# A change to a kernel

A Trainium2 kernel in raw Bass. Each change is traced through the code before it is run; then its result is given, and at the end why.

## The inputs

From the reference program:

~~~python
kernel_name = 'mk_decoder_postln_d1_seqx_r4_15b2f5'
~~~

The reference program's inputs, by name, type and shape:

~~~text
x: float32 [16, 256, 256]
ctx_1024: float32 [16, 120, 256]
L0_attn_attention_mask: int32 [4, 1024]
L0_attn_Wq: float32 [256, 256]
L0_attn_bq: float32 [256]
L0_attn_Wqa: float32 [256, 256]
L0_attn_bqa: float32 [256]
L0_attn_Wk: float32 [256, 256]
L0_attn_bk: float32 [256]
L0_attn_Wka: float32 [256, 256]
L0_attn_bka: float32 [256]
L0_attn_Wv: float32 [256, 256]
L0_attn_bv: float32 [256]
L0_attn_gamma: float32 [256]
L0_attn_beta: float32 [256]
L0_xattn_w_sim: float32 [768]
L0_xattn_b_sim: float32 [1]
L0_xattn_W_qv: float32 [1024, 256]
L0_xattn_b_qv: float32 [256]
L0_ffn_ln1_g: float32 [256]
L0_ffn_ln1_b: float32 [256]
L0_ffn_ln2_g: float32 [256]
L0_ffn_ln2_b: float32 [256]
L0_ffn_Wq: float32 [256, 256]
L0_ffn_bq: float32 [256]
L0_ffn_Wk: float32 [256, 256]
L0_ffn_bk: float32 [256]
L0_ffn_Wv: float32 [256, 256]
L0_ffn_bv: float32 [256]
L0_ffn_Wo: float32 [256, 256]
L0_ffn_bo: float32 [256]
L0_ffn_Wr: float32 [256, 8]
L0_ffn_br: float32 [8]
L0_ffn_e_w1: float32 [8, 256, 1024]
L0_ffn_e_b1: float32 [8, 1024]
L0_ffn_e_w2: float32 [8, 1024, 256]
L0_ffn_e_b2: float32 [8, 256]
~~~

## The kernel

This version passes the check below. Parts that the changes do not touch are left out, as marked.

~~~python
from contextlib import ExitStack
import concourse.bass as bass
from concourse import mybir
F32 = mybir.dt.float32
F32R = mybir.dt.float32r
I32 = mybir.dt.int32
BF16 = mybir.dt.bfloat16
ALU = mybir.AluOpType
ACT = mybir.ActivationFunctionType
AX = mybir.AxisListType
P = 128
B, S, D = 16, 256, 256
T = B * S
NT = T // P
TB = 4
BLK = TB * P
NBLK = T // BLK
SB = BLK // S
KC = D // P
C = 120
H, HD = 16, 16
E, F = 8, 1024
FT = F // P
EPS = 1e-5
TE = 256
PAD = TE
CAP = T
SPARE = TB * E * P
COLS = ["bq", "bk", "gamma", "beta", "w1", "w2", "w3", "g1", "b1", "g2", "b2", "fbq", "fbk", "even", "odd"]
ROWS = {"bv": D, "bqa": D, "bka": D, "bqv": D, "fbv": D, "bo": D, "br": E, "bs": 1}
MATS = ["Wq", "Wqa", "Wk", "Wka", "Wv", "Wf0", "Wf1", "Wf2", "Wf3", "fWq", "fWk", "fWv", "fWo"]
class Count:
    def __init__(self, sem, per):
        self.sem, self.per = sem, per
    def at(self, it, k=None):
        return it * self.per + (self.per if k is None else k)
class Woven:
    def __init__(self, *parts):
        self.steps = (step for part in parts for step in part)
        self.next = next(self.steps, None)
    def through(self, step):
        while self.next is not None and self.next <= step:
            self.next = next(self.steps, None)
def decoder_kernel(nc, x, ctx_in, mats_in, cols_in, rows_in, wr_in, ident_in, tri_in, mask_in, lower_in,
                   slots_in, ids_in, unused_in, zeros_in, w1_in, w2_in, eb1_in, eb2_in, out):
    with ExitStack() as stack:
        def sb(name, shape, dt=F32):
            return stack.enter_context(nc.sbuf_tensor(name, shape, dt))
        def signal(name, per=1):
            return Count(stack.enter_context(nc.semaphore(name)), per)
        ps = stack.enter_context(nc.psum_tensor("ps", [P, 8, 512], F32))
        def pair(bank):
            return ps[:, bank:bank + 2, :].rearrange("p b (t d) -> p (b t) d", t=2)
        def wait_apart(eng, *waits):
            waits = [(sem, value if isinstance(value, int) else eng.to_reg(value)) for sem, value in waits]
            eng.wait_ge(c_loaded.sem, 16)
            for sem, value in waits:
                eng.wait_ge(sem, value)
        def tile_of(bank, t):
            return ps[:, bank + t // 2, (t % 2) * D:(t % 2 + 1) * D]
        h_rows = nc.dram_tensor("h_rows", (T + PAD, D), F32, kind="Internal").ap()
        r_rows = nc.dram_tensor("r_rows", (T + PAD, D), F32, kind="Internal").ap()
        lists = nc.dram_tensor("lists", (E * CAP + SPARE, 2), I32, kind="Internal").ap()
        cols = sb("cols_sb", [P, len(COLS), KC])
        ident = sb("ident_sb", [P, P])
# ... lines 66 to 70 left out
        eps_t = sb("eps_half", [P, TB])
        def load_expert(sp, e):
            sp.dma_start(raw[:, 0:KC * F].rearrange("p (k f) -> p k f", k=KC),
                         w1_in[bass.ds(e, 1)].rearrange("o (k p) f -> p (o k) f", p=P)).then_inc(w_in.sem, 16)
            sp.dma_start(raw[:, KC * F:].rearrange("p (f d) -> p f d", f=FT),
                         w2_in[bass.ds(e, 1)].rearrange("o (f p) d -> p (o f) d", p=P)).then_inc(w_in.sem, 16)
        with ExitStack() as front:
            def fb(name, shape, dt=F32):
                return front.enter_context(nc.sbuf_tensor(name, shape, dt))
            def fsig(name, per=1):
                return Count(front.enter_context(nc.semaphore(name)), per)
            mats = fb("mats_sb", [P, len(MATS), KC, D])
            rows = fb("rows_sb", [P, sum(ROWS.values())])
            wr = fb("wr_sb", [P, KC, E])
            identb = fb("identb", [P, P], BF16)
            tri = fb("tri_sb", [P, 3, P])
            mask = fb("mask_sb", [P, 2, S], BF16)
            eb2 = fb("expert_b2", [E, D])
            ones = fb("ones", [P, P])
            qscale = fb("qscale", [P, 2, KC])
            qbias = fb("qbias", [P, 2, KC])
            W = {n: mats[:, i] for i, n in enumerate(MATS)}
            col = {n: (lambda kc, i=i: cols[:, i, kc:kc + 1]) for i, n in enumerate(COLS)}
            row, at = {}, 0
            for n, w in ROWS.items():
                row[n] = rows[:, at:at + w]
                at += w
            def over_tiles(r, n=TB):
                w = r.shape[1]
                return r.rearrange("p (o d) -> p o d", o=1).to_broadcast([P, n, w])
# ... lines 101 to 125 left out
            AT = fb("AT", [C, BLK])
# ... lines 127 to 141 left out
            PT = fb("PT", [P, 3, 512])
# ... lines 143 to 177 left out
                def __init__(self, name, n):
                    self.parts = fb(name + "_parts", [P, TB, 6])
                    self.mv = fb(name + "_mean_var", [P, TB, 2])
                    self.ve = fb(name + "_var_eps", [P, TB])
                    self.rstd = fb(name + "_rstd", [P, TB])
                    self.stat_done = fsig(name + "_stat_done", n * TB)
                    self.mv_done = fsig(name + "_mv_done", n * TB)
                    self.ve_done = fsig(name + "_ve_done", n)
                    self.rstd_done = fsig(name + "_rstd_done", n)
                    self.out = fsig(name + "_out", n * TB)
# ... lines 188 to 194 left out
            HV = 2
# ... lines 196 to 251 left out
            G = sum(4 * (t % 2 + 1) for t in range(TB))
            BY_ACT = sum(4 for t in range(TB) if t % 2)
# ... lines 254 to 296 left out
            X, Y = 4, 6
            GATED, CROSS, END = 14, 39, 66
            SLOTS = 3 * (G + 2)
            def cross_step(slot):
                free = SLOTS - 8
                if slot < free:
                    return CROSS + (62 - CROSS) * (slot + 1) // free - 1
                return END if slot == SLOTS - 1 else min(62 + slot - free, END - 1)
            def blocks(eng, attention, behind, gated, cross):
                def one_pass(it, has_attention=True, has_behind=True, has_gated=True, has_cross=True):
                    at_x = Woven(*([behind(it - 1)] if has_behind else []) + ([gated(it + 2, has_behind)] if has_gated else []))
                    at_y = Woven(*[cross(it + 1)] if has_cross else [])
                    a, z = 0 if has_behind else GATED, CROSS if has_gated else GATED + 1
                    for slot, _ in enumerate(attention(it) if has_attention else no_attention(it)):
                        at_x.through(a + (z - a) * (slot + 1) // SLOTS - 1)
                        at_y.through(cross_step(slot))
                    at_x.through(END)
# ... lines 314 to 321 left out
            def no_attention(it):
                for _ in range(SLOTS):
                    yield
            def stats(eng, norm, b, n, src):
                per = norm.out.per
                for t in range(TB):
                    eng.bn_stats(norm.parts[:, t, :], src[:, t, :]).then_inc(norm.stat_done.sem, 1)
                for t in range(TB):
                    wait_apart(eng, (norm.stat_done.sem, b * per + n * TB + t + 1))
                    eng.bn_aggr(norm.mv[:, t, :], norm.parts[:, t, :]).then_inc(norm.mv_done.sem, 1)
                eng.wait_ge(norm.mv_done.sem, b * per + n * TB + TB)
                eng.tensor_scalar(norm.ve[:, :], norm.mv[:, :, 1], EPS, None, ALU.add).then_inc(norm.ve_done.sem, 1)
            def normalize(eng, norm, b, n, src, dst):
                eng.wait_ge(norm.rstd_done.sem, norm.rstd_done.at(b, n + 1))
                for t in range(TB):
                    eng.tensor_scalar(dst[:, t, :], src[:, t, :], norm.mv[:, t, 0:1], norm.rstd[:, t:t + 1],
                                      ALU.subtract, ALU.mult).then_inc(norm.out.sem, 1)
            PORTIONS = [(t, (h, h + 1, h + 8, h + 9), 1) if t % 2 == 0 else (t, (h, h + 1), 2)
                        for t in range(TB) for h in range(0, H // (2 - t % 2), 2)]
            LAST = {t: max(g for g in range(G) if PORTIONS[g][0] == t) for t in range(TB)}
            def by_act(g):
                return PORTIONS[g][2] == 2 and g % 2 == 1
            def in_sbuf(eng, it, g):
                n = sum(by_act(i) for i in range(g))
                if by_act(g):
                    eng.wait_ge(pT1_sb.sem, pT1_sb.at(it, n + 1))
                else:
                    eng.wait_ge(pT0_sb.sem, pT0_sb.at(it, g - n + 1))
            def evacuate(eng, it, g):
                eng.wait_ge(pT_ps.sem, pT_ps.at(it, g + 1))
                if g >= 3:
                    eng.wait_ge(pT_used.sem, pT_used.at(it, g - 2))
            @block.sync
            def _(sp):
                sp.dma_start(cols[:, :, :], cols_in).then_inc(c_loaded.sem, 16)
                sp.dma_start(xt[:, :, :], x[0:TB].rearrange("t p d -> p t d")).then_inc(x_in.sem, 16)
                sp.dma_start(rows[:, :], rows_in).then_inc(c_loaded.sem, 16)
                sp.dma_start(ident[:, :], ident_in).then_inc(c_loaded.sem, 16)
                sp.dma_start(tri[:, :, :], tri_in).then_inc(c_loaded.sem, 16)
                sp.dma_start(mask[:, :, :], mask_in).then_inc(c_loaded.sem, 16)
                for i in range(len(MATS)):
                    sp.dma_start(mats[:, i], mats_in[i].rearrange("(k p) n -> p k n", p=P)).then_inc(c_loaded.sem, 16)
                sp.dma_start(wr[:, :, :], wr_in.rearrange("(k p) n -> p k n", p=P)).then_inc(c_loaded.sem, 16)
                sp.dma_start(eb1[:, :, :], eb1_in).then_inc(c_loaded.sem, 16)
                sp.dma_start(eb2[:, :], eb2_in).then_inc(c_loaded.sem, 16)
                sp.dma_start(lower[:, :], lower_in).then_inc(c_loaded.sem, 16)
                sp.dma_start(slots[:, :, :], slots_in).then_inc(c_loaded.sem, 16)
                sp.dma_start(ids[:, :], ids_in).then_inc(c_loaded.sem, 16)
                sp.dma_start(lists[0:E * CAP, :], unused_in).then_inc(lists_set.sem, 16)
                sp.dma_start(h_rows[T:T + PAD, :], zeros_in).then_inc(lists_set.sem, 16)
                sp.dma_start(r_rows[T:T + PAD, :], zeros_in).then_inc(lists_set.sem, 16)
                sp.dma_start(ctx[:, :, :], ctx_in[0:SB].rearrange("b c d -> c b d")).then_inc(ctx_in_.sem, 16)
                def load_x(b):
                    sp.wait_ge(a_sum.sem, a_sum.at(b - 1))
                    sp.dma_start(xt[:, :, :], x[bass.ds(b * TB, TB)].rearrange("t p d -> p t d")).then_inc(x_in.sem, 16)
                def load_context(b):
                    sp.wait_ge(hq_ps.sem, hq_ps.at(b - 1))
                    sp.dma_start(ctx[:, :, :], ctx_in[bass.ds(b * SB, SB)].rearrange("b c d -> c b d")).then_inc(ctx_in_.sem, 16)
                def store_block(b):
                    rows_of = bass.ds(b * BLK, BLK)
                    sp.wait_ge(ln2.out.sem, ln2.out.at(b))
                    sp.dma_start(h_rows[rows_of, :].rearrange("(t p) d -> p t d", p=P), h2n[:, :, :]).then_inc(h_out.sem, 16)
                    sp.wait_ge(r_sb.sem, r_sb.at(b))
                    sp.dma_start(r_rows[rows_of, :].rearrange("(t p) d -> p t d", p=P), rt_[:, :, :]).then_inc(r_out.sem, 16)
                load_x(1)
                load_expert(sp, 0)
                for b in range(1, 3):
                    load_context(b)
                    load_x(b + 1)
                with sp.Fori(1, NBLK - 3) as it:
                    store_block(it - 1)
                    load_context(it + 2)
                    load_x(it + 3)
                store_block(NBLK - 4)
                load_context(NBLK - 1)
                for b in range(NBLK - 3, NBLK):
                    store_block(b)
                sp.wait_ge(lists_set.sem, 48)
                sp.wait_ge(h_out.sem, 16 * NBLK)
                sp.wait_ge(r_out.sem, 16 * NBLK)
            NLOAD = 5 + len(MATS) + 3 + 3
# ... lines 403 to 410 left out
                def root(norm, b, n):
                    pool.wait_ge(norm.ve_done.sem, norm.ve_done.at(b, n + 1))
                    pool.tensor_tensor(norm.rstd[:, :], norm.ve[:, :], eps_t[:, :], ALU.pow).then_inc(norm.rstd_done.sem, 1)
                def scatter(b, a, z):
                    for j in range(a, z):
                        pool.indirect_dma_start(lists, bass.IndirectOffsetOnAxis(dst[:, j:j + 1], 0), pairs[:, j, :], None)\
                            .then_inc(scattered.sem, 16)
                def keep(b):
                    pool.wait_ge(lnc.out.sem, lnc.out.at(b, TB))
                    if not (isinstance(b, int) and b == 0):
                        pool.wait_ge(acc_xa.sem, acc_xa.at(b - 1))
                    pool.tensor_tensor(xb[:, :, :], x2[:, :, :], over_tiles(row["bo"]), ALU.add).then_inc(kept.sem, 1)
                    pool.tensor_copy(xr[:, :, :], x2[:, :, :]).then_inc(kept.sem, 1)
# ... lines 424 to 456 left out
                def cross(b):
                    yield 39
                    pool.wait_ge(ln.out.sem, ln.out.at(b))
                    if not (isinstance(b, int) and b == 0):
                        pool.wait_ge(b_sum.sem, b_sum.at(b - 1))
                    pool.tensor_tensor(x1b[:, :, :], x1[:, :, :], over_tiles(row["bqv"]), ALU.add).then_inc(x1b_sb.sem, 1)
                    yield 55
                    root(lnc, b, 0)
                    yield 57
                    root(lnc, b, 1)
                blocks(pool, no_attention, behind, gated, cross)
            @block.scalar
            def _(act):
                act.wait_ge(c_loaded.sem, 16 * NLOAD)
                act.wait_ge(consts.sem, 8)
                def scaled(b, ready, bank, dst, scale, shift, done):
                    for kc in range(KC):
                        act.wait_ge(ready.sem, ready.at(b, kc + 1))
                        act.activation(dst[:, kc, :], ps[:, bank + kc, :], ACT.Identity, bias=col[shift](kc),
                                       scale=col[scale](kc)).then_inc(done.sem, 1)
                def shifted(b, ready, bank, dst, bias, done):
                    for mc in range(KC):
                        act.wait_ge(ready.sem, ready.at(b, mc + 1))
                        act.activation(dst[:, mc, :], ps[:, bank + mc, :], ACT.Identity, bias=col[bias](mc)).then_inc(done.sem, 1)
                def feature_exp(b, n):
                    act.wait_ge(lg_nm.sem, lg_nm.at(b, n + 1))
                    for t in range(TB):
                        act.activation(pt[:, t, :], lg[:, t, :], ACT.Exp, bias=nm[:, t:t + 1], scale=D ** -0.5,
                                       accum_out=sm[:, t:t + 1]).then_inc(p_sb.sem, 1)
                def gated(b, has_behind):
                    yield 17
                    scaled(b, hT_ps, X, hT, "gamma", "beta", hT_sb)
                    yield 19
                    shifted(b, q_ps, X, qT, "bq", qT_sb)
                    yield 21
                    shifted(b, k_ps, X, kT, "bk", kT_sb)
                    yield 26
                    feature_exp(b, 0)
                    yield 32
                    feature_exp(b, 1)
# ... lines 497 to 530 left out
                def attention(it):
                    for g in range(G + 2):
                        yield
                        if g < G:
                            t, heads, nb = PORTIONS[g]
                            L = P * nb
# ... lines 537 to 564 left out
            def _(dve):
                dve.wait_ge(c_loaded.sem, 16 * NLOAD)
                dve.memset(taken[:, :], 0.0).then_inc(consts.sem, 1)
                dve.tensor_copy(identb[:, :], ident[:, :]).then_inc(consts.sem, 1)
                for eo, n in enumerate(("even", "odd")):
                    i = COLS.index(n)
# ... lines 571 to 575 left out
                def feature_logits(b, n, bias):
                    for t in range(TB):
                        if t % 2 == 0:
                            wait_apart(dve, (lg_ps.sem, lg_ps.at(b, n * HV + t // 2 + 1)))
                        dve.tensor_tensor_reduce(lg[:, t, :], tile_of(X, t), row[bias], 1.0, -3.0e38, ALU.add, ALU.max,
                                                 mx[:, t:t + 1]).then_inc(lg_sb.sem, 1)
                    dve.wait_ge(lg_sb.sem, lg_sb.at(b, n * TB + TB))
                    dve.tensor_scalar(nm[:, :], mx[:, :], -(D ** -0.5), None, ALU.mult).then_inc(lg_nm.sem, 1)
                def feature_weight(b, n):
                    dve.wait_ge(p_sb.sem, p_sb.at(b, n * TB + TB))
                    dve.reciprocal(rs[:, :], sm[:, :]).then_inc(p_rs.sem, 1)
                    dve.wait_ge(p_rs.sem, p_rs.at(b, n + 1))
                    for t in range(TB):
                        if t % 2 == 0:
                            dve.wait_ge(tok_ps.sem, tok_ps.at(b, n * HV + t // 2 + 1))
                        dve.scalar_tensor_tensor(wt[:, t, :], pt[:, t, :], rs[:, t:t + 1], tile_of(X, t),
                                                 ALU.mult, ALU.mult).then_inc(w_sb.sem, 1)
                def half(bank, i):
                    return ps[:, bank + i, :].rearrange("p (t d) -> p t d", t=2), slice(2 * i, 2 * i + 2)
                def values(b, ready, bank, dst, bias, done):
                    for i in range(HV):
                        dve.wait_ge(ready.sem, ready.at(b, i + 1))
                        v, ts = half(bank, i)
                        dve.tensor_tensor(dst[:, ts, :], v, over_tiles(row[bias], 2), ALU.add).then_inc(done.sem, 1)
# ... lines 600 to 633 left out
                def cross(b):
# ... lines 635 to 643 left out
                    dve.tensor_scalar(cnm[:, :], cmx[:, :], -1.0, None, ALU.mult).then_inc(sim_nm.sem, 1)
                    dve.scalar_tensor_tensor(bm[:, :], cmx[:, :], row["bs"], sim[:, :, C], ALU.add, ALU.add).then_inc(sim_nm.sem, 1)
                    yield 47
                    dve.wait_ge(bp_sb.sem, bp_sb.at(b))
# ... lines 648 to 693 left out
                def attention(it):
                    for g in range(G + 2):
                        if g < G:
# ... lines 697 to 700 left out
                            dve.wait_ge(s_mx.sem, s_mx.at(it, g + 1))
                            dve.tensor_scalar(nm4[:, g % 2, 0:len(heads)], mx4[:, g % 2, 0:len(heads)], -1.0, None, ALU.mult).then_inc(s_nm.sem, 1)
                        yield
                        if 1 <= g <= G and not by_act(g - 1):
# ... lines 705 to 720 left out
                def behind(b):
# ... lines 722 to 766 left out
                    dve.tensor_tensor(dst[:, :], d3[:, :], slots[:, 0, :], ALU.add).then_inc(listed.sem, 1)
                    dve.tensor_copy(pairs[:, :, 1].bitcast(F32), rw[:, :, :].rearrange("p t e -> p (t e)")).then_inc(listed.sem, 1)
                    dve.tensor_copy(pairs[:, :, 0].rearrange("p (t e) -> p t e", t=TB),
                                    ids[:, :].rearrange("p (t o) -> p t o", o=1).to_broadcast([P, TB, E])).then_inc(listed.sem, 1)
                    dve.wait_ge(listed.sem, listed.at(b, 3))
                    dve.tensor_scalar(ids[:, :], ids[:, :], float(BLK), None, ALU.add).then_inc(listed.sem, 1)
# ... lines 773 to 779 left out
                dve.wait_ge(pos_sb.sem, pos_sb.at(NBLK - 1))
                dve.tensor_scalar(ci[:, 0, :], taken[0:1, :], float(TE - 1), None, ALU.add).then_inc(counted.sem, 1)
                dve.wait_ge(counted.sem, 1)
                dve.tensor_scalar(ci[:, 1, :], ci[:, 0, :], TE.bit_length() - 1, None, ALU.logical_shift_right).then_inc(counted.sem, 1)
                dve.wait_ge(counted.sem, 2)
                dve.tensor_scalar(cf[:, 0, :], ci[:, 1, :], 2.0, None, ALU.max).then_inc(counted.sem, 1)
# ... lines 786 to 792 left out
            def _(pe):
# ... lines 794 to 796 left out
                def to_features(src, bank, done, kcs=range(KC)):
                    for kc in kcs:
                        for t in range(TB):
                            ins = pe.transpose(ps[:, bank + kc, t * P:(t + 1) * P], src[:, t, kc * P:(kc + 1) * P], ident[:, :])
                        ins.then_inc(done.sem, 1)
                def to_tokens(b, src, done, free, n):
                    for i in range(HV):
                        pe.wait_ge(free.sem, free.at(b, n * TB + 2 * i + 2))
                        for t in (2 * i, 2 * i + 1):
                            for kc in range(KC):
                                ins = pe.transpose(tile_of(X, t)[:, kc * P:(kc + 1) * P], src[:, kc, t * P:(t + 1) * P], ident[:, :])
                        ins.then_inc(done.sem, 1)
                def weight_rows(b, w, src, bank, done, free=None):
                    for mc in range(KC):
                        if free:
                            pe.wait_ge(free.sem, free.at(b, free.per // KC * (mc + 1)))
                        for kc in range(KC):
                            ins = pe.matmul(ps[:, bank + mc, :], w[:, kc, mc * P:(mc + 1) * P], src[:, kc, :],
                                            start=(kc == 0), stop=(kc == KC - 1))
                        ins.then_inc(done.sem, 1)
# ... lines 817 to 829 left out
                def gated(b, has_behind):
# ... lines 831 to 864 left out
                    for t in range(TB):
# ... lines 866 to 870 left out
                        else:
                            pe.matmul(o, tri[:, 1, :], wt[:, t - 1, :], start=True, stop=False)
                            pe.matmul(o, tri[:, 2, :], wt[:, t, :], start=False, stop=True).then_inc(pk_ps.sem, 1)
                def cross(b):
                    yield 39
# ... lines 876 to 896 left out
                            ins = pe.matmul(ps[:, Y, t * P + C:t * P + C + 1], x1T[:, kc, tok], col["w1"](kc),
                                            start=(kc == 0), stop=(kc == KC - 1))
                    ins.then_inc(sim_ps.sem, 1)
                    yield 46
                    pe.wait_ge(sim_nm.sem, sim_nm.at(b))
                    for t in range(TB):
                        ins = pe.matmul(ps[0:1, Y + 1, t * P:(t + 1) * P], bm[:, t:t + 1], ident[:, :], start=True, stop=True)
                    ins.then_inc(mrow_ps.sem, 1)
                    yield 48
                    pe.wait_ge(A_sb.sem, A_sb.at(b))
                    for t in range(TB):
                        ins = pe.transpose(ps[0:C, Y, t * P:(t + 1) * P], cw[:, t, :], ident[:, :])
                    ins.then_inc(AT_ps.sem, 1)
                    pe.wait_ge(g_sb.sem, g_sb.at(b))
                    pe.matmul(ps[:, Y + 1, 0:SB], ones[0:1, :], bg[:, :], start=True, stop=True).then_inc(g_ps.sem, 1)
                    yield 50
                    pe.wait_ge(AT_sb.sem, AT_sb.at(b))
# ... lines 914 to 941 left out
                    yield 65
                    token_rows(b, lambda t: [(chT, W["fWv"])], Y, sv_ps, skT_sb)
                def attention(it):
                    def scores(g):
                        t, heads, nb = PORTIONS[g]
                        b, L = t // 2, P * nb
                        if g == 0:
                            pe.wait_ge(qz_sb.sem, qz_sb.at(it))
                            pe.wait_ge(skT_sb.sem, skT_sb.at(it))
                        if g >= 2:
                            pe.wait_ge(s_p.sem, s_p.at(it, g - 1))
                        pe.matmul(ps[:, g % 2, :].rearrange("p (e k) -> p e k", k=L), identb[:, :],
                                  mask[:, 0:1, S - L:S].to_broadcast([P, len(heads), L]), start=True, stop=False, skip_group_check=True)
                        for h, head in enumerate(heads):
                            kc, row0 = head // 8, head % 8 // 2 * 2 * HD
                            rows_ = slice(row0, row0 + 2 * HD)
                            ins = pe.matmul(ps[:, g % 2, h * L:(h + 1) * L], qz[rows_, head % 2, kc, t * P:(t + 1) * P],
                                            skT[rows_, kc, b * S:b * S + L], start=False, stop=True, skip_group_check=True)
                        ins.then_inc(s_ps.sem, 1)
                    def turn(g):
                        pe.wait_ge(s_p.sem, s_p.at(it, g + 1))
                        if g:
                            in_sbuf(pe, it, g - 1)
                        for i in range(4):
                            ins = pe.transpose(ps[:, 2, i * P:(i + 1) * P], p2[:, g % 2, i * P:(i + 1) * P], ident[:, :])
                        ins.then_inc(pT_ps.sem, 1)
                    def weigh(g):
# ... lines 969 to 990 left out
                def behind(b):
# ... lines 992 to 1012 left out
                    for t in range(TB):
                        o = ps[:, X, t * E:(t + 1) * E]
                        for u in range(t):
                            pe.matmul(o, onesb[:, :], rm[:, u, :], start=(u == 0), stop=False)
                        pe.matmul(o, lower[:, :], rm[:, t, :], start=(t == 0), stop=True)
                    for t in range(TB):
                        ins = pe.matmul(ps[:, X, TB * E:TB * E + E], onesb[:, :], rm[:, t, :], start=(t == 0), stop=(t == TB - 1))
                    ins.then_inc(pos_ps.sem, 1)
                    yield 11
                    pe.wait_ge(rl_out.sem, rl_out.at(b))
                    for t in range(TB):
                        ins = pe.matmul(ps[0:E, X + 1, t * P:(t + 1) * P], rw[:, t, :], ident[:, :], start=True, stop=True)
                    ins.then_inc(wT_ps.sem, 1)
                    yield 13
                    pe.wait_ge(wT_sb.sem, wT_sb.at(b))
                    pe.wait_ge(pos_sb.sem, pos_sb.at(b))
                    for t in range(TB):
                        ins = pe.matmul(tile_of(X, t), wT[:, t * P:(t + 1) * P], eb2[:, :], start=True, stop=True)
                    ins.then_inc(mb_ps.sem, 1)
                blocks(pe, attention, behind, gated, cross)
        with ExitStack() as back:
            def bb(name, shape, dt=F32):
                return back.enter_context(nc.sbuf_tensor(name, shape, dt))
            def bsig(name, per=1):
                return Count(back.enter_context(nc.semaphore(name)), per)
            RING = 4
            NW = 8
            WC = (KC * F + FT * D) // NW
# ... lines 1041 to 1085 left out
            def w1_of(w, j):
                return w[:, j, 0:KC * F].rearrange("p (k f) -> p k f", k=KC)
            def w2_of(w, j):
                return w[:, j, KC * F:].rearrange("p (f d) -> p f d", f=FT)
            def experts(eng, run):
                with eng.Fori(0, E // 2 - 1) as half:
                    for j in range(2):
                        run(half * 2 + j, j, False)
                for j in range(2):
                    run(E - 2 + j, j, j == 1)
            def tiles_of(eng, e):
                mine = eng.value_load(tiles[0:1, 0, bass.ds(e, 1)], min_val=2, max_val=CAP // TE)
                before = eng.value_load(tiles[0:1, 1, bass.ds(e, 1)], min_val=0, max_val=E * CAP // TE)
                return mine, before
            def list_part(e, k):
                return lists[bass.ds(e * CAP + k * TE, TE), :].rearrange("(h p) c -> p h c", p=P)
            @block.sync
            def _(sp):
                sp.dma_start(lis[:, :, :], unused_in[0:TE, :].rearrange("(h p) c -> p h c", p=P)).then_inc(lis_in.sem, 16)
                sp.wait_ge(w_split_lo.sem, w_split_lo.at(0))
                load_expert(sp, 1)
                def expert(e, j, last):
                    mine, before = tiles_of(sp, e)
                    if not (last or isinstance(e, int)):
                        sp.wait_ge(w_split_lo.sem, w_split_lo.at(e + 1))
                        load_expert(sp, e + 2)
                    with sp.Fori(0, mine) as k:
                        sp.wait_ge(sc_done.sem, sc_done.at(before + k + 1))
                        sp.dma_start(lis[:, :, :], list_part(e, k)).then_inc(lis_in.sem, 16)
                experts(sp, expert)
                sp.wait_ge(all_scattered.sem, 1)
                for j in range(2):
                    sp.nop().then_inc(stored[j].sem, 16)
                with sp.Fori(0, NBLK // 2) as i:
                    for j in range(2):
                        sp.wait_ge(stored[j].sem, stored[j].at(i))
                        sp.dma_start(rt[:, j], r_rows[bass.ds(i * 2 * BLK + j * BLK, BLK), :].rearrange("(t p) d -> p t d", p=P)).then_inc(r_in[j].sem, 16)
                for j in range(2):
                    sp.wait_ge(stored[j].sem, 16 * NBLK // 2 + 16)
            @block.gpsimd
            def _(pool):
                pool.memset(y[:, :, :], 0.0).then_inc(y_sb.sem, 2)
                pool.nop().then_inc(T_ps.sem, 1)
                pool.wait_ge(y_sb.sem, 2)
                pool.wait_ge(lis_in.sem, 16)
                for h in range(2):
                    pool.indirect_dma_start(r_rows, bass.IndirectOffsetOnAxis(lis[:, h, 0:1], 0), y[:, h, :], None,
                                            compute_op=ALU.add).then_inc(sc_done.sem, 16)
                def load_rows(e, k, n):
                    wait_apart(pool, (T_ps.sem, T_ps.at(n)))
                    pool.dma_start(li[:, :, :], list_part(e, k)).then_inc(li_in.sem, 16)
                    wait_apart(pool, (li_in.sem, li_in.at(n)))
                    for h in range(2):
                        pool.indirect_dma_start(hg[:, h, :], None, h_rows, bass.IndirectOffsetOnAxis(li[:, h, 0:1], 0)).then_inc(hg_in.sem, 16)
                def add_rows(n):
                    wait_apart(pool, (y_sb.sem, y_sb.at(n)), (lis_in.sem, lis_in.at(n)), (sc_done.sem, sc_done.at(n)))
                    for h in range(2):
                        pool.indirect_dma_start(r_rows, bass.IndirectOffsetOnAxis(lis[:, h, 0:1], 0), y[:, h, :], None,
                                                compute_op=ALU.add).then_inc(sc_done.sem, 16)
                def expert(e, j, last):
                    mine, before = tiles_of(pool, e)
                    with pool.Fori(0, mine) as k:
                        load_rows(e, k, before + k)
                        add_rows(before + k)
                    if last:
                        load_rows(0, 0, before + mine)
                        add_rows(before + mine)
                        wait_apart(pool, (sc_done.sem, sc_done.at(before + mine + 1)), (hg_in.sem, hg_in.at(before + mine)))
                        pool.memset(ors[:, :], 0.0).then_inc(all_scattered.sem, 1)
                experts(pool, expert)
                pool.wait_ge(all_scattered.sem, 1)
                with pool.Fori(0, NBLK) as i:
                    pool.wait_ge(o_ve.sem, o_ve.at(i))
                    pool.tensor_tensor(ors[:, :], ove[:, :], eps_t[:, :], ALU.pow).then_inc(o_rstd.sem, 1)
            @block.scalar
            def _(act):
                act.nop().then_inc(mid_sb.sem, RING)
                def split_hi(e, j, c):
                    act.activation(whi[:, j, c * WC:(c + 1) * WC], raw[:, c * WC:(c + 1) * WC], ACT.Copy).then_inc(w_split_hi.sem, 1)
                def h_out_of_psum(n):
                    act.wait_ge(T_ps.sem, T_ps.at(n) + 1)
                    for kc in range(KC):
                        act.activation(hT[:, kc, :], ps[:, 4, kc * TE:(kc + 1) * TE], ACT.Identity, bias=cols[:, COLS.index("b2"), kc:kc + 1],
                                       scale=cols[:, COLS.index("g2"), kc:kc + 1]).then_inc(hT_sb.sem, 1)
                act.wait_ge(w_in.sem, w_in.at(0))
                for c in range(NW):
                    split_hi(0, 0, c)
                h_out_of_psum(0)
                def tile(n, j, split=None):
                    for f in range(FT):
                        act.wait_ge(up_ps.sem, up_ps.at(n, f + 1))
                        act.wait_ge(mid_lo.sem, mid_lo.at(n, f + 1))
                        act.activation(mid[:, f % RING, :], ps[:, f % RING, 0:TE], ACT.Gelu, bias=b1e[:, j, f:f + 1]).then_inc(mid_sb.sem, 1)
                        if split:
                            split(f)
                    h_out_of_psum(n + 1)
                def expert(e, j, last):
                    mine, before = tiles_of(act, e)
                    act.activation(b1e[:, j, :], eb1[:, bass.ds(e, 1), :].rearrange("p o f -> p (o f)"), ACT.Copy).then_inc(b1_set.sem, 1)
                    act.wait_ge(b1_set.sem, b1_set.at(e))
                    if last:
                        tile(before, j)
                    else:
                        act.wait_ge(w_in.sem, w_in.at(e + 1))
                        act.wait_ge(mid_used.sem, before * FT + RING)
                        tile(before, j, lambda c: split_hi(e + 1, 1 - j, c))
                    with act.Fori(1, mine) as k:
                        tile(before + k, j)
                experts(act, expert)
                with act.Fori(0, NBLK // 2) as i:
                    for j in range(2):
                        act.wait_ge(o_out.sem, i * 2 * TB + (j + 1) * TB)
                        act.dma_start(out[bass.ds(i * 2 * TB + j * TB, TB)].rearrange("t p d -> p t d"), ob[:, j]).then_inc(stored[j].sem, 16)
            @block.vector
            def _(dve):
                dve.nop().then_inc(mid_lo.sem, RING)
                def split_lo(e, j, c):
                    dve.wait_ge(w_split_hi.sem, w_split_hi.at(e, c + 1))
                    w = slice(c * WC, (c + 1) * WC)
                    dve.tensor_tensor(wlo[:, j, w], raw[:, w], whi[:, j, w].bitcast(F32), ALU.subtract).then_inc(w_split_lo.sem, 1)
                def split_h(n):
                    dve.wait_ge(hT_sb.sem, hT_sb.at(n))
                    dve.tensor_copy(hh[:, :, :], hT[:, :, :]).then_inc(h_hi.sem, 1)
                    dve.wait_ge(h_hi.sem, h_hi.at(n))
                    dve.tensor_tensor(hl[:, :, :], hT[:, :, :], hh[:, :, :].bitcast(F32), ALU.subtract).then_inc(h_lo.sem, 1)
                for c in range(NW):
                    split_lo(0, 0, c)
                split_h(0)
                def tile(n, split=None):
                    for f in range(FT):
                        dve.wait_ge(mid_sb.sem, mid_sb.at(n, f + 1) + RING)
                        dve.wait_ge(mid_used.sem, mid_used.at(n, f + 1))
                        dve.tensor_copy(midh[:, f % RING, :], mid[:, f % RING, :]).then_inc(mid_hi.sem, 1)
                        dve.wait_ge(mid_hi.sem, mid_hi.at(n, f + 1))
                        dve.tensor_tensor(midl[:, f % RING, :], mid[:, f % RING, :], midh[:, f % RING, :].bitcast(F32),
                                          ALU.subtract).then_inc(mid_lo.sem, 1)
                        if split and f:
                            split(f - 1)
                    split_h(n + 1)
                    if split:
                        split(FT - 1)
                    dve.wait_ge(mid_used.sem, mid_used.at(n) + RING)
                    dve.wait_ge(lis_in.sem, lis_in.at(n + 1))
                    for h in range(2):
                        dve.tensor_scalar(y[:, h, :], ps[:, 5, h * D:(h + 1) * D], lis[:, h, 1:2].bitcast(F32), None,
                                          ALU.mult).then_inc(y_sb.sem, 1)
                def expert(e, j, last):
                    mine, before = tiles_of(dve, e)
                    tile(before, None if last else lambda c: split_lo(e + 1, 1 - j, c))
                    with dve.Fori(1, mine) as k:
                        tile(before + k)
                experts(dve, expert)
                with dve.Fori(0, NBLK // 2) as i:
                    for j in range(2):
                        k = i * 2 + j
                        dve.wait_ge(r_in[j].sem, r_in[j].at(i))
                        for t in range(TB):
                            dve.bn_stats(ost[:, t, :], rt[:, j, t, :]).then_inc(o_st.sem, 1)
                        for t in range(TB):
                            wait_apart(dve, (o_st.sem, o_st.at(k, t + 1)))
                            dve.bn_aggr(omv[:, t, :], ost[:, t, :]).then_inc(o_mv.sem, 1)
                        dve.wait_ge(o_mv.sem, o_mv.at(k))
                        dve.tensor_scalar(ove[:, :], omv[:, :, 1], EPS, None, ALU.add).then_inc(o_ve.sem, 1)
                        dve.wait_ge(o_rstd.sem, o_rstd.at(k))
                        dve.wait_ge(stored[j].sem, stored[j].at(i))
                        for t in range(TB):
                            dve.tensor_scalar(ob[:, j, t, :], rt[:, j, t, :], omv[:, t, 0:1], ors[:, t:t + 1], ALU.subtract, ALU.mult).then_inc(o_out.sem, 1)
            @block.tensor
            def _(pe):
                pe.nop().then_inc(mid_used.sem, RING)
                def turn(n):
                    pe.wait_ge(hg_in.sem, hg_in.at(n))
                    for h in range(2):
                        for kc in range(KC):
                            ins = pe.transpose(ps[:, 4, kc * TE + h * P:kc * TE + (h + 1) * P], hg[:, h, kc * P:(kc + 1) * P], ident[:, :])
                    ins.then_inc(T_ps.sem, 1)
                turn(0)
                def tile(n, j):
                    def up(f):
                        pe.wait_ge(mid_sb.sem, mid_sb.at(n, f + 1))
                        fs = slice(f * P, (f + 1) * P)
                        terms = ((w1_of(whi, j), hh), (w1_of(wlo, j), hh), (w1_of(whi, j), hl))
                        for i, (w, h) in enumerate(terms):
                            for kc in range(KC):
                                ins = pe.matmul(ps[:, f % RING, 0:TE], w[:, kc, fs], h[:, kc, :],
                                                start=(i == 0 and kc == 0), stop=(i == 2 and kc == KC - 1))
                        ins.then_inc(up_ps.sem, 1)
                    def down(f):
                        pe.wait_ge(mid_lo.sem, mid_lo.at(n, f + 1) + RING)
                        if f == 0:
                            pe.wait_ge(y_sb.sem, y_sb.at(n))
                        for h in range(2):
                            hs = slice(h * P, (h + 1) * P)
                            terms = ((midh, w2_of(whi, j)), (midh, w2_of(wlo, j)), (midl, w2_of(whi, j)))
                            for i, (m, w) in enumerate(terms):
                                ins = pe.matmul(ps[:, 5, h * D:(h + 1) * D], m[:, f % RING, hs], w[:, f, :],
                                                start=(f == 0 and i == 0 and h == 0), stop=(f == FT - 1 and i == 2),
                                                skip_group_check=True)
                        ins.then_inc(mid_used.sem, 1)
                    pe.wait_ge(h_lo.sem, h_lo.at(n))
                    LEAD = 3
                    for f in range(LEAD):
                        up(f)
                    for f in range(FT):
                        if f + LEAD < FT:
                            up(f + LEAD)
                        if f + LEAD == FT:
                            turn(n + 1)
                        down(f)
                def expert(e, j, last):
                    mine, before = tiles_of(pe, e)
                    wait_apart(pe, (w_split_lo.sem, w_split_lo.at(e)))
                    with pe.Fori(0, mine) as k:
                        tile(before + k, j)
                experts(pe, expert)
def kernel(**inputs):
# ... lines 1302 to 1318 left out
    rvec = {"bv": g[a + "bv"], "bqa": g[a + "bqa"], "bka": g[a + "bka"], "bqv": g[xa + "b_qv"],
            "fbv": g[ff + "bv"], "bo": g[ff + "bo"], "br": g[ff + "br"], "bs": g[xa + "b_sim"]}
    rows = np.broadcast_to(np.concatenate([rvec[n] for n in ROWS]), (P, sum(ROWS.values())))
    Wf = g[xa + "W_qv"]
    mat = {"Wq": g[a + "Wq"], "Wqa": g[a + "Wqa"], "Wk": g[a + "Wk"], "Wka": g[a + "Wka"], "Wv": g[a + "Wv"],
           "fWq": g[ff + "Wq"], "fWk": g[ff + "Wk"], "fWv": g[ff + "Wv"], "fWo": g[ff + "Wo"]}
    for i in range(4):
        mat[f"Wf{i}"] = Wf[i * D:(i + 1) * D]
    mats = np.stack([mat[n] for n in MATS])
    ident = np.eye(P, dtype=f32)
    t = np.arange(P)
    le = t[:, None] <= t[None, :]
    tri = np.stack([le / (t + 1.0), np.ones((P, P)) / (t + P + 1.0), le / (t + P + 1.0)], 1).astype(f32)
    mask = np.zeros((P, 2, S), np.dtype(mb.dt.np(mb.dt.bfloat16)))
    mask[:, :, P:] = np.where(t[None, :] > t[:, None], -1e30, 0.0)[:, None, :]
    spare = E * CAP + (np.arange(TB * E)[None, :] * P + t[:, None]).astype(f32)
    start = np.tile(np.arange(E) * CAP, TB)[None, :].astype(f32)
    unused = np.zeros((E * CAP, 2), np.int32)
    unused[:, 0] = T + np.arange(E * CAP) % PAD
    arrays = {
        "x": g["x"].reshape(NT, P, D), "ctx": g["ctx_1024"], "mats": mats, "cols": cols, "rows": rows,
        "wr": g[ff + "Wr"], "ident": ident, "tri": tri, "mask": mask,
        "lower": (t[:, None] < t[None, :]).astype(mask.dtype), "slots": np.stack([spare, start - spare], 1),
        "ids": (t[:, None] + P * np.arange(TB)[None, :]).astype(f32), "unused": unused, "zeros": np.zeros((PAD, D), f32),
        "w1": g[ff + "e_w1"], "w2": g[ff + "e_w2"],
        "eb1": g[ff + "e_b1"].reshape(E, FT, P).transpose(2, 0, 1), "eb2": g[ff + "e_b2"],
# ... lines 1345 to 1347 left out
    args = [nc.dram_tensor(k, v.shape, mb.dt.from_np(v.dtype), kind="ExternalInput").ap() for k, v in arrays.items()]
    args.append(nc.dram_tensor("out", (NT, P, D), F32, kind="ExternalOutput").ap())
# ... lines 1350 to 1353 left out
~~~

## The check

Each version is built for the chip and then run in the instruction-level simulator with its race detector on. The run must end, and the outputs must be finite and agree with the reference within bounds. A version can fail by a data race, a semaphore race, a deadlock, NaN or inf, wrong values, a read of memory that it has not written, or a refusal by the build. The simulator fills memory that was never written with NaN and refuses most reads of bytes that still belong to an earlier tile.

## Change 1, to the kernel above

~~~diff
--- before.py
+++ after.py
@@ -1102,16 +1102,24 @@
             @block.sync
             def _(sp):
                 sp.dma_start(lis[:, :, :], unused_in[0:TE, :].rearrange("(h p) c -> p h c", p=P)).then_inc(lis_in.sem, 16)
+                sp.wait_ge(lis_in.sem, 16)
+                sp.dma_start(lis[:, :, :], unused_in[0:TE, :].rearrange("(h p) c -> p h c", p=P)).then_inc(lis_in.sem, 16)
                 sp.wait_ge(w_split_lo.sem, w_split_lo.at(0))
                 load_expert(sp, 1)
+                def load_list(e, k, n):
+                    sp.wait_ge(T_ps.sem, T_ps.at(n))
+                    sp.dma_start(li[:, :, :], list_part(e, k)).then_inc(li_in.sem, 16)
                 def expert(e, j, last):
                     mine, before = tiles_of(sp, e)
                     if not (last or isinstance(e, int)):
                         sp.wait_ge(w_split_lo.sem, w_split_lo.at(e + 1))
                         load_expert(sp, e + 2)
                     with sp.Fori(0, mine) as k:
-                        sp.wait_ge(sc_done.sem, sc_done.at(before + k + 1))
+                        load_list(e, k, before + k)
+                        sp.wait_ge(sc_done.sem, sc_done.at(before + k + 2))
                         sp.dma_start(lis[:, :, :], list_part(e, k)).then_inc(lis_in.sem, 16)
+                    if last:
+                        load_list(0, 0, before + mine)
                 experts(sp, expert)
                 sp.wait_ge(all_scattered.sem, 1)
                 for j in range(2):
@@ -1124,16 +1132,14 @@
                     sp.wait_ge(stored[j].sem, 16 * NBLK // 2 + 16)
             @block.gpsimd
             def _(pool):
-                pool.memset(y[:, :, :], 0.0).then_inc(y_sb.sem, 2)
+                pool.memset(y[:, :, :], 0.0).then_inc(y_sb.sem, 2 * y_sb.per)
                 pool.nop().then_inc(T_ps.sem, 1)
-                pool.wait_ge(y_sb.sem, 2)
-                pool.wait_ge(lis_in.sem, 16)
+                pool.wait_ge(y_sb.sem, 2 * y_sb.per)
+                pool.wait_ge(lis_in.sem, 2 * 16)
                 for h in range(2):
                     pool.indirect_dma_start(r_rows, bass.IndirectOffsetOnAxis(lis[:, h, 0:1], 0), y[:, h, :], None,
                                             compute_op=ALU.add).then_inc(sc_done.sem, 16)
-                def load_rows(e, k, n):
-                    wait_apart(pool, (T_ps.sem, T_ps.at(n)))
-                    pool.dma_start(li[:, :, :], list_part(e, k)).then_inc(li_in.sem, 16)
+                def load_rows(n):
                     wait_apart(pool, (li_in.sem, li_in.at(n)))
                     for h in range(2):
                         pool.indirect_dma_start(hg[:, h, :], None, h_rows, bass.IndirectOffsetOnAxis(li[:, h, 0:1], 0)).then_inc(hg_in.sem, 16)
@@ -1145,12 +1151,14 @@
                 def expert(e, j, last):
                     mine, before = tiles_of(pool, e)
                     with pool.Fori(0, mine) as k:
-                        load_rows(e, k, before + k)
+                        load_rows(before + k)
                         add_rows(before + k)
                     if last:
-                        load_rows(0, 0, before + mine)
-                        add_rows(before + mine)
-                        wait_apart(pool, (sc_done.sem, sc_done.at(before + mine + 1)), (hg_in.sem, hg_in.at(before + mine)))
+                        end = before + mine
+                        load_rows(end)
+                        add_rows(end)
+                        add_rows(end + 1)
+                        wait_apart(pool, (sc_done.sem, sc_done.at(end + 2)), (hg_in.sem, hg_in.at(end)))
                         pool.memset(ors[:, :], 0.0).then_inc(all_scattered.sem, 1)
                 experts(pool, expert)
                 pool.wait_ge(all_scattered.sem, 1)
@@ -1225,7 +1233,7 @@
                     if split:
                         split(FT - 1)
                     dve.wait_ge(mid_used.sem, mid_used.at(n) + RING)
-                    dve.wait_ge(lis_in.sem, lis_in.at(n + 1))
+                    dve.wait_ge(lis_in.sem, lis_in.at(n + 2))
                     for h in range(2):
                         dve.tensor_scalar(y[:, h, :], ps[:, 5, h * D:(h + 1) * D], lis[:, h, 1:2].bitcast(F32), None,
                                           ALU.mult).then_inc(y_sb.sem, 1)
~~~

### Trace

1. The hunks, in order.
 - sync prologue: a second identical load of `lis` from `unused_in[0:TE]`, behind `sp.wait_ge(lis_in.sem, 16)`.
 - sync: new `load_list(e, k, n)` waits `T_ps.at(n)` and loads `li`, incrementing `li_in`. In the loop it precedes the `lis` load, whose wait moves from `sc_done.at(before + k + 1)` to `+ 2`. After the last expert, `load_list(0, 0, before + mine)`.
 - gpsimd prologue: `y_sb` is incremented by `2 * y_sb.per`; the waits become `2 * y_sb.per` and `2 * 16`.
 - gpsimd: `load_rows(n)` loses the `T_ps` wait and the `li` load; the tail gains `add_rows(end + 1)` and a wait at `end + 2`.
 - vector: the `lis_in` wait becomes `at(n + 2)`.
 - Not altered: the PE's `pe.wait_ge(y_sb.sem, y_sb.at(n))`, the vector's writes of `y`, and `add_rows`'s own waits.

2. Periods. The declarations of `y_sb`, `lis_in`, `sc_done`, `li_in`, `hg_in`, `T_ps` are left out, but the uses fix them. `at(it)` is `it*per + per`. Vector adds 1 per h, so 2 per tile: `y_sb.per` = 2, agreeing with the old memset's 2. `sc_done` gets 2×16 per scatter: 32. `hg_in`: 32. `lis_in` and `li_in`: 16. `T_ps`: 1.

3. The intent: scatters lag by one more tile. Old order at loop n: `add_rows(n)` waits `y_sb.at(n)` = 2n+2, met by the memset (2) plus tiles 0..n-1. So old `add_rows(n)` scattered tile n-1, and the prologue scatter was a zero one. New: the memset gives 4, so `add_rows(n)` at 2n+2 requires only tiles 0..n-2. It scatters tile n-2's `y`, if `y` still holds it. Question: does `y`, which is a single buffer (`y[:, :, :]`, indexed by h only), survive until then?

4. Run the first trips. Pool: memset, `y_sb` = 4; waits `lis_in` 32; prologue scatter, `sc_done` to 32. n=0: `load_rows(0)` waits `li_in` 16. `add_rows(0)` waits `y_sb` ≥ 2 (already 4), `lis_in` ≥ 16 (already 32), `sc_done` ≥ 32. It scatters zeros again using `lis` rows `unused`. `sc_done` reaches 64.
 Sync: n=0: `load_list` waits `T_ps.at(0)` = 1 (the pool's nop), loads `li`. Then it waits `sc_done.at(2)`: `before + k + 2` = 2 gives 96?

5. Evaluate that: `at(2)` = 2·32+32 = 96. The old wait was `at(1)` = 64, that is prologue scatter plus `add_rows(0)`. The new one at n=0 needs prologue, `add_rows(0)` and `add_rows(1)`. So the `lis` load for tile 0 follows `add_rows(1)`, consistent with a lag of two if `add_rows(1)` scatters zeros too.

6. `add_rows(1)`, pool n=1: first `load_rows(1)` waits `li_in.at(1)` = 32. That needs sync's second `load_list`. Sync issues in program order: `load_list(0)`, wait `sc_done` ≥ 96, `lis` load, and only then `load_list(1)`. So at n=0 sync stands at `sc_done` ≥ 96. Current `sc_done`: prologue 32 + `add_rows(0)` 32 = 64. The next 32 come from `add_rows(1)`, which on the pool queue stands behind `load_rows(1)`'s `wait_apart(pool, (li_in.sem, li_in.at(n)))` = 32, while `li_in` is 16.

7. Could some other increment break this? `li_in.sem` is incremented only by `load_list` in the new code (the pool's `li` load is removed); is there an initial increment? `li_in` waits used `at(n)` with the nth load giving 16(n+1) in the passing version, so no preset is implied, and a preset would have made old waits vacuous; the printed back-half blocks show none. `sc_done` is incremented by the prologue scatter and `add_rows` only. Does the first expert's `tiles_of` give `mine` ≥ 2 (`min_val=2`), so is k=1 always reached for expert 0? Yes, so `load_rows(1)` is in the loop, with `before` = 0. All other engines only wait on what these two supply.

8. Re-check the prologue for an extra count of `sc_done`. The prologue's `for h in range(2)` issues two indirect DMAs, 16 each: 32 in all. `add_rows(0)` waits `sc_done.at(0)` = 32, which agrees with per = 32. Were per 16, `at(0)` would be 16 and the old sync wait `at(1)` = 32 would be met by the prologue alone, letting `lis` be overwritten under `add_rows(0)`; so 32 stands. The cycle therefore is: sync waits for `add_rows(1)`; pool waits for `load_list(1)`, which sits behind sync's wait.

9. Who else stalls? Vector's tile 0 waits `lis_in.at(2)` = 48: the third `lis` load, which sync never issues. Vector stops there. PE does `turn(1)` inside tile 0, needing `hg_in.at(0)` = 32 in `turn(0)`, and `hg_in.at(1)` = 64 for `turn(1)`, which pool never gives. Every engine stops.

10. Remaining places, apart from the hang. The PE wait `y_sb.at(n)` = 2n+2 guards bank 5 before `down(0)` of tile n; with the memset's 4, tile n needs only tile n-2's copy out, so for n=1 PE could write bank 5 while vector still reads tile 0's result: if bank 5 is the only accumulator (`ps[:, 5, ...]`), that is an unguarded PSUM overlap. Vector, however, is the one stuck at tile 0, and PE cannot reach tile 1's `down(0)` since tile 0's `turn(1)` precedes `down(5)`, and `turn(1)` never passes. Likewise `add_rows(1)` vs vector's write of `y` at tile 0: vector would wait for `lis_in` 48, after `add_rows(1)`, which orders them.

11. The prologue `lis` reload: the wait at 16 orders the two writes; pool reads after 32. That closes. The `li` reload is guarded by `T_ps.at(n)`, the PE's transpose of the gathered rows, which follows `hg_in`, so the gather has read `li`. It closes too.

12. The doubled reach of the lag is what fails: one sync queue holds `load_list(n+1)` behind a wait that `add_rows(n+1)` satisfies, and pool holds `add_rows(n+1)` behind `load_list(n+1)`. Certain at n=0 on every schedule, with counts 64 against 96 and 16 against 32. The bank 5 overlap is only reachable past this point, so ranks second. The forecast is a hang in the expert phase's first trip.

Verdict before the run: it deadlocks (chance of passing: 3 in 100).

### Result

The version deadlocked.

~~~text
DeadlockException: Deadlock detected!
simulate(): machine quiescent with 17 timeline(s) still parked — deadlock:
  Core 0: SP waits for DVE, DVE waits for ACT, ACT waits for PE, PE waits for PL, PL waits for SP.
  The program has branches, so an instruction said to be still to come may never run.
  Core 0: SP is stuck at I-9434 (FusedRegOps, just before kernel.py:73): w_split_lo (Sem220) is 8 and must be >= 16. DVE I-7649 (TensorTensor, kernel.py:1213) would add 1, but comes 21 instructions after I-7584, where DVE is stuck; 23 more instructions would ad
~~~

## Trying a fix

The cut message has SP at `w_split_lo` 8, needing 16: at `e` = 0 that is `w_split_lo.at(e + 1)`, before `load_expert(sp, e + 2)`. The change put `load_list(0, 0, 0)` behind it. Pool therefore lacks `li`, PE lacks `hg`, ACT lacks T, DVE lacks `hT`, and DVE never splits expert 1, which would add the other 8. Steps 4-8 found a second cycle behind this one: list n+1 stands behind the `lis` load of tile n, whose `sc_done` wait needs `add_rows(n+1)`. One repair is to issue list n+1 before both waits, across experts too, in the sync loop. The PE's `y_sb.at(n)` (step 10) has the same offset slip: the memset now gives 4, so it misses tile n-1.

~~~diff
--- before.py
+++ after.py
@@ -1112,13 +1112,15 @@
                 def expert(e, j, last):
                     mine, before = tiles_of(sp, e)
+                    with sp.Fori(1, mine) as k:
+                        load_list(e, k, before + k)
+                        sp.wait_ge(sc_done.sem, sc_done.at(before + k + 1))
+                        sp.dma_start(lis[:, :, :], list_part(e, k - 1)).then_inc(lis_in.sem, 16)
                     if not (last or isinstance(e, int)):
                         sp.wait_ge(w_split_lo.sem, w_split_lo.at(e + 1))
                         load_expert(sp, e + 2)
-                    with sp.Fori(0, mine) as k:
-                        load_list(e, k, before + k)
-                        sp.wait_ge(sc_done.sem, sc_done.at(before + k + 2))
-                        sp.dma_start(lis[:, :, :], list_part(e, k)).then_inc(lis_in.sem, 16)
-                    if last:
-                        load_list(0, 0, before + mine)
+                    load_list(0 if last else e + 1, 0, before + mine)
+                    sp.wait_ge(sc_done.sem, sc_done.at(before + mine + 1))
+                    sp.dma_start(lis[:, :, :], list_part(e, mine - 1)).then_inc(lis_in.sem, 16)
+                load_list(0, 0, 0)
                 experts(sp, expert)
                 sp.wait_ge(all_scattered.sem, 1)
@@ -1282,5 +1284,5 @@
                         pe.wait_ge(mid_lo.sem, mid_lo.at(n, f + 1) + RING)
                         if f == 0:
-                            pe.wait_ge(y_sb.sem, y_sb.at(n))
+                            pe.wait_ge(y_sb.sem, y_sb.at(n + 1))
                         for h in range(2):
                             hs = slice(h * P, (h + 1) * P)
~~~

List 0 is now issued before the experts, and list n+1 before `lis` n. `mine` is at least 2, so list `before` + 1 precedes the `w_split_lo` wait. Counts stay N+1 for `li` and N+2 for `lis`. PE's 2n+4 covers the memset and tiles 0 to n-1. Left are the new index `mine - 1`, registers on SP, and the ordering of the first list read after the front half, which likely rests on the block's end and on the pool's `T_ps` increment. Chance of passing: 80 in 100.

The patched version passed the check.

The pass bears out both reorderings on sync; it was a simulator pass, not run on a chip. The patch cures the fault and keeps the lag of two tiles. It gives up an early load: `load_expert(sp, e + 2)` now follows expert `e`'s whole tile loop. The PE hunk, `y_sb.at(n + 1)`, was not tested alone, so its need is not proven. What orders the first read of `lists` stays a guess at left-out lines.

## Why change 1 failed

A wait on an in-order queue also holds back every load issued after it, so none of the increments that the wait counts may depend on one of those loads. Vector's prologue splits only expert 0, and the splits of expert 1 come inside `tile(0)`, which starts only once the first list has been gathered and turned.

In the first kernel the same sync wait was harmless, because pool loaded `li` itself. A chip would hang too: by the code, each of these waits needs an increment that is queued behind another.

The trace in hindsight. The outcome was right, but by a wrong first cause: step 6 names sync's `sc_done` wait.

Step 4, "loads `li`": sync never gets there; `w_split_lo` is 8 against 16. Its "`sc_done` reaches 64" is 32.

Step 6, "sync stands at `sc_done` ≥ 96" with "`li_in` is 16": sync stands at `w_split_lo`, and `li_in` is 0. The step's sum of 64 for `sc_done` is 32.

Step 7, "only wait on what these two supply": vector supplies `w_split_lo`, which gates sync.

Step 8, "The cycle therefore is": that is the later cycle, not the printed one, which runs through all five engines.

Step 9, "Vector stops there": likely at `split_h(0)`. The same step puts PE at `turn(1)`; by the code PE stops at `turn(0)`, since pool never gives even `hg_in` 32. Step 10's "stuck at tile 0" repeats the error for vector.

Step 10, "unguarded PSUM overlap": `down(0)` of tile 1 waits for tile 1's first `mid_lo`, issued on vector's FIFO queue after tile 0's bank 5 reads. The patched version raises the PE's `y_sb` count as well.

Step 12, "64 against 96 and 16 against 32": the first stop is 8 against 16, so "The doubled reach of the lag is what fails" names the later cycle.

The 96 cycle stands in the code behind the reported one and was never reached in a run; the patched version removes it too.

To carry over. When a load moves to another engine's queue, list every wait standing ahead of it on that queue, from the first loop trip, and follow each one's producer back to see whether it needs the moved load.
